# A change to a kernel

A Trainium2 kernel in raw Bass. Each change is traced through the code before it is run; then its result is given, and at the end why.

## The inputs

From the reference program:

~~~python
kernel_name = 'mk_gnn_preln_d1_gnn_r64_0878eb'
_drawn_inputs = setup_inputs
def setup_inputs(seed: int=0):
    np.random.seed(seed)
    _w = jnp.asarray
    def _rec_inputs():
        import jax
        import jax.numpy as jnp
        _gk = jax.random.key(seed)
        x = -0.000202 + 1 * jax.random.normal(jax.random.fold_in(_gk, 1), (100000, 64), jnp.float32)
        src = jax.random.randint(jax.random.fold_in(_gk, 2), (25000,), 0, 100000, jnp.int32)
        dst = jax.random.randint(jax.random.fold_in(_gk, 3), (25000,), 0, 100000, jnp.int32)
        _o = jnp.argsort(dst, stable=True)
        src = src[_o]
        dst = dst[_o]
        edge_attr_32 = 0.000189758 + 1.00013 * jax.random.normal(jax.random.fold_in(_gk, 11), (25000, 32), jnp.float32)
        return (x, src, dst, edge_attr_32)
    x, src, dst, edge_attr_32 = _rec_inputs()
    def _L0_gnn_setup():
        import jax, jax.numpy as jnp
        import numpy as np
        N_NODES = 100000
        N_EDGES = 25000
        NODE_F = 64
        EDGE_F = 32
        BN_EPS = 1e-05
        key = jax.random.key(seed)
        ks = jax.random.split(key, 8)
        in_dim = 2 * NODE_F + EDGE_F
        scale = 1.0 / np.sqrt(in_dim)
        return {'node_attrs': jax.random.normal(ks[0], (N_NODES, NODE_F), jnp.float32), 'edge_index': jax.random.randint(ks[1], (2, N_EDGES), 0, N_NODES, jnp.int64), 'edge_attrs': jax.random.normal(ks[2], (N_EDGES, EDGE_F), jnp.float32), 'W_f': jax.random.normal(ks[3], (in_dim, NODE_F), jnp.float32) * scale, 'b_f': jnp.zeros((NODE_F,), jnp.float32), 'W_s': jax.random.normal(ks[4], (in_dim, NODE_F), jnp.float32) * scale, 'b_s': jnp.zeros((NODE_F,), jnp.float32), 'gamma': jnp.ones((NODE_F,), jnp.float32), 'beta': jnp.zeros((NODE_F,), jnp.float32)}
    _L0_gnn_all = _L0_gnn_setup()
    _L0_gnn_in = {k: v for k, v in _L0_gnn_all.items() if k in ('W_f', 'b_f', 'W_s', 'b_s', 'gamma', 'beta')}
    del _L0_gnn_all
    return {'x': x, 'src': src, 'dst': dst, 'edge_attr_32': edge_attr_32, 'L0_gnn_W_f': _L0_gnn_in['W_f'], 'L0_gnn_b_f': _L0_gnn_in['b_f'], 'L0_gnn_W_s': _L0_gnn_in['W_s'], 'L0_gnn_b_s': _L0_gnn_in['b_s'], 'L0_gnn_gamma': _L0_gnn_in['gamma'], 'L0_gnn_beta': _L0_gnn_in['beta']}
def setup_inputs(seed=0):
    import zlib
    import numpy as np
    out = dict(_drawn_inputs(seed))
    spreads = {'L0_gnn_b_f': (0.0, 0.8),
     'L0_gnn_b_s': (0.0, 0.8),
     'L0_gnn_gamma': (1.0, 0.2),
     'L0_gnn_beta': (0.0, 0.1)}
    factors = {}
    for name, (base, spread) in spreads.items():
        noise = np.random.default_rng([zlib.crc32(name.encode()), seed]).standard_normal(out[name].shape)
        drawn = base * np.exp(spread * noise) if base else spread * noise
        out[name] = jnp.asarray(drawn.astype(out[name].dtype))
    for name, factor in factors.items():
        out[name] = (out[name] * factor).astype(out[name].dtype)
    return out
~~~

## The kernel

This version passes the check below. Parts that the changes do not touch are left out, as marked.

~~~python
from contextlib import ExitStack
import concourse.bass as bass
from concourse import mybir
F32 = mybir.dt.float32
BF16 = mybir.dt.bfloat16
I32 = mybir.dt.int32
ALU = mybir.AluOpType
ACT = mybir.ActivationFunctionType
AX = mybir.AxisListType
P = 128
NODES, EDGES, F, EF = 100000, 25000, 64, 32
EPS = 1e-5
TILES = 4
PAIRS = TILES // 2
GATHERED = 2 * TILES
BULK = 16
ROWS = GATHERED + BULK
E_COLS = EDGES // P
E_REST = EDGES - P * E_COLS
ALL_TILES = E_COLS + 1
GROUPS = ALL_TILES // TILES
LAST = GROUPS - 1
N_ROWS = NODES // P
N_REST = NODES - P * N_ROWS
LAST_ROWS = N_ROWS - BULK * LAST
UNROLL = 6
ITERS = LAST // UNROLL
SLOTS = 3
SPILL = 17
KEPT_ROWS = (GROUPS - SPILL) * BULK
ACC_LAG = 5
DUMP = 3 * P
assert ALL_TILES == TILES * GROUPS and ITERS * UNROLL == LAST and UNROLL % SLOTS == 0
assert 0 < LAST_ROWS < BULK
S_BLK = 64
K_BLK = 64
BLOCKS = [(r, min(S_BLK, SPILL * BULK - r)) for r in range(0, SPILL * BULK, S_BLK)]
SPILLED_BLOCKS = len(BLOCKS)
BLOCKS += [(r, min(K_BLK, N_ROWS - r)) for r in range(SPILL * BULK, N_ROWS, K_BLK)]
NB = len(BLOCKS)
M_BUFS = 4
SQ_ROWS = 16
SQ_BUFS = 3
Y_ROWS = 32
BANK_ROWS = 8
SPLIT = 3
class Group:
    def __init__(self, it, off):
        self.it, self.off = it, off
    def back(self, n):
        return Group(self.it, self.off - n)
    @property
    def known(self):
        return isinstance(self.it, int)
    @property
    def n(self):
        return self.it * UNROLL + self.off
    def slot(self, ring):
        return self.off % ring
    def uses(self, ring):
        return self.it * (UNROLL // ring) + self.off // ring
    def exists(self):
        return not self.known or 0 <= self.n < GROUPS
def wait_group(eng, sem, g, per=1):
    if not g.known or g.n >= 0:
        eng.wait_ge(sem, per * (g.n + 1) if per > 1 else g.n + 1)
def run_groups(eng, step, extra):
    for u in range(UNROLL):
        step(Group(0, u))
    with eng.Fori(1, ITERS) as it:
        for u in range(UNROLL):
            step(Group(it, u))
    for u in range(1 + extra):
        step(Group(ITERS, u))
def build(nc, x, src, dst, ea, w_f, b_f, w_s, b_s, gamma, beta, out, msgs, y_spill):
    x_rows = x[0:P * N_ROWS, :].rearrange("(p r) f -> p r f", p=P)
    ea_tiles = ea[0:P * E_COLS, :].rearrange("(p t) f -> p t f", p=P)
    m_rows = msgs[0:P * N_ROWS, :].rearrange("(p r) f -> p r f", p=P)
    out_rows = out[0:P * N_ROWS, :].rearrange("(p r) f -> p r f", p=P)
    with ExitStack() as outer:
        def sem(name):
            return outer.enter_context(nc.semaphore(name))
        def keep(name, shape, dt=F32):
            return outer.enter_context(nc.sbuf_tensor(name, shape, dt))
        y_kept = keep("y_kept", [P, KEPT_ROWS, F])
        ones = keep("ones", [P, P])
        ident = keep("ident", [P, P])
        eps_col = keep("eps_col", [P, 1])
        one_col = keep("one_col", [P, 1])
        msg_sum = keep("msg_sum", [P, F])
        stage_one(nc, sem, x, src, dst, ea, w_f, b_f, w_s, b_s, msgs, y_spill,
                  x_rows, ea_tiles, m_rows, y_kept, ones, ident, eps_col, one_col, msg_sum)
        stage_two(nc, sem, msgs, y_spill, gamma, beta, out, m_rows, out_rows,
                  y_kept, ones, ident, eps_col, msg_sum)
def stage_one(nc, sem, x, src, dst, ea, w_f, b_f, w_s, b_s, msgs, y_spill,
              x_rows, ea_tiles, m_rows, y_kept, ones, ident, eps_col, one_col, msg_sum):
    with ExitStack() as ctx:
        def sb(name, shape, dt=F32):
            return ctx.enter_context(nc.sbuf_tensor(name, shape, dt))
        def ps(name, shape):
            return ctx.enter_context(nc.psum_tensor(name, shape, F32))
# ... lines 102 to 113 left out
        xg = sb("xg", [P, SLOTS, ROWS, F])
        eas = sb("eas", [P, SLOTS, TILES, EF])
        xc = sb("xc", [P, 2, ROWS, F])
        sq = sb("sq", [P, ROWS, F])
        row_sum = sb("row_sum", [P, ROWS])
        row_ssq = sb("row_ssq", [P, ROWS])
        row_lnv = sb("row_lnv", [P, ROWS])
        row_rstd = sb("row_rstd", [P, ROWS])
# ... lines 122 to 128 left out
        before = sb("before", [P, PAIRS, 2, P])
# ... lines 130 to 146 left out
        prep = sem("prep")
        zeros_set = sem("zeros_set")
        table_zeroed = sem("table_zeroed")
        loaded = [sem(f"loaded{i}") for i in range(SLOTS)]
        gathered = [sem(f"gathered{i}") for i in range(SLOTS)]
        staged = sem("staged")
        gathers_begun = sem("gathers_begun")
        own_staged = sem("own_staged")
        summed = sem("summed")
        centred = sem("centred")
        squared = sem("squared")
        ssq_done = sem("ssq_done")
        lnv_done = sem("lnv_done")
        rstd_done = sem("rstd_done")
        h_done = sem("h_done")
        y_done = sem("y_done")
        spilled = sem("spilled")
        ea_turned = sem("ea_turned")
        ea_copied = sem("ea_copied")
        z_turned = sem("z_turned")
# ... lines 167 to 182 left out
        slots_free = sem("slots_free")
        sum_started = sem("sum_started")
        sum_kept = sem("sum_kept")
        LOADS = 2
        LAST_LOADS = 5
        block = ctx.enter_context(nc.Block())
        @block.sync
        def _(sp):
            for c, v in enumerate((src, dst)):
                sp.dma_start(ids[:, c, 0:E_COLS],
                             v[0:P * E_COLS].rearrange("(p t) -> p t", p=P)).then_inc(ids_loaded, 16)
                sp.dma_start(ids[0:E_REST, c, E_COLS:ALL_TILES],
                             v[P * E_COLS:EDGES].rearrange("(p t) -> p t", t=1)).then_inc(ids_loaded, 16)
                sp.dma_start(ids[E_REST:P, c, E_COLS:ALL_TILES],
                             v[0:P - E_REST].rearrange("(p t) -> p t", t=1)).then_inc(ids_loaded, 16)
            def load(g):
                s = g.slot(SLOTS)
                wait_group(sp, y_done, g.back(SLOTS))
                wait_group(sp, ea_turned, g.back(SLOTS))
                if g.known and g.n == LAST:
                    sp.dma_start(xg[:, s, GATHERED:GATHERED + LAST_ROWS, :],
                                 x_rows[:, BULK * LAST:N_ROWS, :]).then_inc(loaded[s], 16)
                    sp.dma_start(xg[0:N_REST, s, GATHERED + LAST_ROWS, :],
                                 x[P * N_ROWS:NODES, :]).then_inc(loaded[s], 16)
                    sp.dma_start(eas[:, s, 0:TILES - 1, :],
                                 ea_tiles[:, E_COLS - TILES + 1:E_COLS, :]).then_inc(loaded[s], 16)
                    sp.dma_start(eas[0:E_REST, s, TILES - 1, :],
                                 ea[P * E_COLS:EDGES, :]).then_inc(loaded[s], 16)
                    sp.dma_start(eas[E_REST:P, s, TILES - 1, :],
                                 ea[0:P - E_REST, :]).then_inc(loaded[s], 16)
                elif not g.known or g.n < LAST:
                    sp.dma_start(xg[:, s, GATHERED:ROWS, :],
                                 x_rows[:, bass.ds(g.n * BULK, BULK), :]).then_inc(loaded[s], 16)
                    sp.dma_start(eas[:, s, :, :],
                                 ea_tiles[:, bass.ds(g.n * TILES, TILES), :]).then_inc(loaded[s], 16)
            run_groups(sp, load, 0)
        @block.gpsimd
        def _(pool):
            pool.sem_inc(slots_free, PAIRS * UNROLL - 1)
            pool.memset(ident[:, :], 0.0).then_inc(masks_set, 1)
            pool.memset(earlier[:, :], 1.0).then_inc(masks_set, 1)
            pool.wait_ge(masks_set, 2)
            pool.affine_select(out=ident[:, :], in_=ident[:, :], compare_op=ALU.not_equal, fill=1.0,
                               base=0, pattern=[[-1, P]], channel_multiplier=1).then_inc(masks_made, 1)
            pool.affine_select(out=earlier[:, :], in_=earlier[:, :], compare_op=ALU.is_gt, fill=0.0,
                               base=0, pattern=[[1, P]], channel_multiplier=-1).then_inc(masks_made, 1)
            def gather(g, q):
                s = g.slot(SLOTS)
                for j in (2 * q, 2 * q + 1):
                    for c in range(2):
                        pool.indirect_dma_start(
                            xg[:, s, 2 * j + c, :], None, x,
                            bass.IndirectOffsetOnAxis(ap=gidx[:, g.slot(UNROLL), c, j:j + 1], axis=0),
                        ).then_inc(gathered[s], 16)
            def accumulate(g, q):
                if g.known:
                    pairs = g.n * PAIRS + q
                    if pairs:
                        pool.wait_ge(accumulated, 32 * pairs)
                else:
                    pool.wait_ge(accumulated, 32 * PAIRS * g.n + 32 * q)
                pool.sem_inc(slots_free, 1)
                for j in (2 * q, 2 * q + 1):
                    pool.indirect_dma_start(
                        msgs, bass.IndirectOffsetOnAxis(ap=target[:, g.slot(UNROLL), j:j + 1], axis=0),
                        comb[:, g.slot(UNROLL), j, :], None, compute_op=ALU.add,
                    ).then_inc(accumulated, 16)
            def step(g):
                old = g.back(ACC_LAG)
                if g.known and g.n == ACC_LAG:
                    pool.wait_ge(table_zeroed, 16 * (UNROLL + 2))
                if not g.known or g.n < GROUPS:
                    wait_group(pool, staged, g)
                    wait_group(pool, centred, g.back(SLOTS))
                    pool.sem_inc(gathers_begun, 1)
                    gather(g, 0)
                if old.exists():
                    wait_group(pool, comb_copied, old)
                    wait_group(pool, target_done, old)
                    accumulate(old, 0)
                if not g.known or g.n < GROUPS:
                    gather(g, 1)
                if old.exists():
                    accumulate(old, 1)
            for u in range(UNROLL):
                step(Group(0, u))
            with pool.Fori(1, ITERS) as it:
                for u in range(UNROLL):
                    step(Group(it, u))
            for u in range(1 + ACC_LAG):
                step(Group(ITERS, u))
            pool.wait_ge(accumulated, 16 * ALL_TILES)
        @block.vector
        def _(dve):
# ... lines 277 to 281 left out
            dve.memset(one_col[:, :], 1.0)
            dve.memset(eps_col[:, :], EPS).then_inc(consts, 1)
            dve.wait_ge(masks_made, 2)
            dve.tensor_reduce(small[:, 0:1], earlier[:, :], AX.X, ALU.add).then_inc(prep, 1)
            dve.wait_ge(prep, 1)
            for j in range(TILES):
# ... lines 288 to 296 left out
            dve.tensor_scalar(src_f[:, E_COLS:ALL_TILES], small[:, 3:4], small[:, 1:2], small[:, 2:3],
                              ALU.mult, ALU.add).then_inc(prep, 1)
            dve.wait_ge(prep, 4)
            dve.tensor_copy(own[:, 0, :], src_f[:, 0:TILES]).then_inc(own_staged, 1)
            def stage_indices(g):
                dve.tensor_copy(gidx[:, g.slot(UNROLL), :, :],
                                ids[:, :, bass.ds(g.n * TILES, TILES)]).then_inc(staged, 1)
                wait_group(dve, target_done, g.back(UNROLL))
                dve.tensor_copy(own[:, g.slot(UNROLL), :],
                                src_f[:, bass.ds(g.n * TILES, TILES)]).then_inc(own_staged, 1)
            def sums(g):
                s = g.slot(SLOTS)
                dve.wait_ge(gathered[s], 16 * GATHERED * g.uses(SLOTS) + 16 * GATHERED)
                extra = 16 * (LAST_LOADS - LOADS) if g.known and g.n == LAST else 0
                dve.wait_ge(loaded[s], 16 * LOADS * g.uses(SLOTS) + 16 * LOADS + extra)
                wait_group(dve, centred, g.back(1))
                dve.tensor_reduce(row_sum[:, :], xg[:, s, :, :], AX.X, ALU.add).then_inc(summed, 1)
            def centre(g):
                wait_group(dve, summed, g)
                wait_group(dve, z_turned, g.back(2))
                wait_group(dve, y_done, g.back(2))
                dve.scalar_tensor_tensor(
                    out=xc[:, g.slot(2), :, :], in0=row_sum[:, :].unsqueeze(2).to_broadcast([P, ROWS, F]),
                    scalar=-1.0 / F, in1=xg[:, g.slot(SLOTS), :, :], op0=ALU.mult, op1=ALU.add,
                ).then_inc(centred, 1)
            def sum_squares(g):
                wait_group(dve, squared, g)
                wait_group(dve, lnv_done, g.back(1))
                dve.tensor_reduce(row_ssq[:, :], sq[:, :, :], AX.X, ALU.add).then_inc(ssq_done, 1)
            def same_source(g):
                wait_group(dve, src_spread, g)
                wait_group(dve, comb_done, g.back(1))
                cols = own[:, g.slot(UNROLL), :].rearrange("p (q b) -> p q b", q=PAIRS)
                for q in range(PAIRS):
                    ins = dve.tensor_tensor(
                        same[:, q, :, :],
                        ps_src[:, 2 * q:2 * q + 2, :].rearrange("p a i -> p (a i)").unsqueeze(1)
                        .to_broadcast([P, 2, 2 * P]),
                        cols[:, q, :].unsqueeze(2).to_broadcast([P, 2, 2 * P]), ALU.is_equal)
                ins.then_inc(same_done, 1)
                wait_group(dve, same_done, g)
                for a in range(2):
                    ins = dve.tensor_tensor(before[:, :, a, :], same[:, :, a, a * P:(a + 1) * P],
                                            earlier[:, :].unsqueeze(1).to_broadcast([P, PAIRS, P]), ALU.mult)
                ins.then_inc(before_done, 1)
            def targets(g):
                wait_group(dve, comb_done, g)
                rows = own[:, g.slot(UNROLL), :]
                wait_group(dve, moved_done, g.back(1))
                dve.tensor_tensor(gap[:, :], dump_row[:, :], rows, ALU.subtract).then_inc(gap_done, 1)
                wait_group(dve, gap_done, g)
                wait_group(dve, target_done, g.back(1))
                dve.scalar_tensor_tensor(out=moved[:, :], in0=ps_n[:, :], scalar=0.0, in1=gap[:, :],
                                         op0=ALU.is_gt, op1=ALU.mult).then_inc(moved_done, 1)
                wait_group(dve, moved_done, g)
                wait_group(dve, slots_free, g, PAIRS)
                dve.tensor_tensor(target[:, g.slot(UNROLL), :], moved[:, :], rows, ALU.add).then_inc(target_done, 1)
            def softplus(g):
                wait_group(dve, spl_done, g)
                wait_group(dve, msg_done, g.back(1))
                wait_group(dve, gate_done, g.back(1))
                dve.scalar_tensor_tensor(out=soft[:, :, :], in0=ps_v[g.slot(2)][:, :, :], scalar=0.0, in1=spl[:, :, :],
                                         op0=ALU.max, op1=ALU.add).then_inc(soft_done, 1)
            def normalise(g):
                wait_group(dve, rstd_done, g)
                h = xc[:, g.slot(2), :, :]
                dve.scalar_tensor_tensor(out=h, in0=h, scalar=0.0,
                                         in1=row_rstd[:, :].unsqueeze(2).to_broadcast([P, ROWS, F]),
                                         op0=ALU.max, op1=ALU.mult).then_inc(h_done, 1)
            def residual(g, spill):
                wait_group(dve, h_done, g)
                if not spill:
                    dve.wait_ge(spilled, 16 * SPILL)
                row = g.n * BULK - (0 if spill else SPILL * BULK)
                dve.tensor_tensor(y_kept[:, bass.ds(row, BULK), :], xc[:, g.slot(2), GATHERED:ROWS, :],
                                  xg[:, g.slot(SLOTS), GATHERED:ROWS, :], ALU.add).then_inc(y_done, 1)
            def message(g):
                wait_group(dve, gate_done, g)
                wait_group(dve, comb_done, g.back(1))
                dve.tensor_tensor(msg[:, :, :], gate[:, :, :], soft[:, :, F:2 * F], ALU.mult).then_inc(msg_done, 1)
            def step(g, spill):
                now = not g.known or g.n < GROUPS
                if g.back(3).exists():
                    message(g.back(3))
                if now and not (g.known and g.n == LAST):
                    stage_indices(g.back(-1))
                if g.back(1).exists():
                    sum_squares(g.back(1))
                if now:
                    sums(g)
                    centre(g)
                if g.back(1).exists():
                    normalise(g.back(1))
                    residual(g.back(1), spill)
                if g.back(2).exists():
                    same_source(g.back(2))
                    softplus(g.back(2))
                if g.back(3).exists():
                    targets(g.back(3))
# ... lines 396 to 398 left out
            dve.tensor_scalar(w_e[:, :, 0:F], w_e[:, :, 0:F], -1.0, None, ALU.mult)
            dve.tensor_scalar(b_row[:, :, 0:F], b_row[:, :, 0:F], -1.0, None, ALU.mult).then_inc(prep, 1)
            for u in range(1, UNROLL):
                step(Group(0, u), True)
            first_kept = (SPILL + 1) // UNROLL
            with dve.Fori(1, first_kept) as it:
                for u in range(UNROLL):
                    step(Group(it, u), True)
            with dve.Fori(first_kept, ITERS) as it:
                for u in range(UNROLL):
                    step(Group(it, u), False)
            for u in range(4):
                step(Group(ITERS, u), False)
        @block.scalar
        def _(act):
            act.wait_ge(zeros_set, 1)
            whole = N_ROWS // BULK * BULK
            def zero_table(u):
                n = whole // UNROLL
                act.dma_start(m_rows[:, u * n:(u + 1) * n, :].rearrange("p (n r) f -> p n (r f)", r=BULK),
                              zeros[:, :].unsqueeze(1).to_broadcast([P, n // BULK, BULK * F])
                              ).then_inc(table_zeroed, 16)
                if u == UNROLL - 1:
                    act.dma_start(m_rows[:, whole:N_ROWS, :],
                                  zeros[:, 0:(N_ROWS - whole) * F].rearrange("p (r f) -> p r f", f=F)
                                  ).then_inc(table_zeroed, 16)
                    rest = (N_REST + DUMP) // 32
                    act.dma_start(msgs[P * N_ROWS:NODES + DUMP, :].rearrange("(p r) f -> p (r f)", p=32),
                                  zeros[0:32, 0:rest * F]).then_inc(table_zeroed, 16)
            act.wait_ge(consts, 1)
            def square(g):
                wait_group(act, centred, g)
                wait_group(act, ssq_done, g.back(1))
                act.activation(sq[:, :, :], xc[:, g.slot(2), :, :], ACT.Square).then_inc(squared, 1)
            def rstd(g):
                wait_group(act, ssq_done, g)
                wait_group(act, rstd_done, g.back(1))
                act.activation(row_lnv[:, :], row_ssq[:, :], ACT.Ln, bias=eps_col[:, 0:1],
                               scale=1.0 / F).then_inc(lnv_done, 1)
                wait_group(act, lnv_done, g)
                wait_group(act, h_done, g.back(1))
                act.activation(row_rstd[:, :], row_lnv[:, :], ACT.Exp, scale=-0.5).then_inc(rstd_done, 1)
            def gates(g):
                wait_group(act, soft_done, g)
                wait_group(act, msg_done, g.back(1))
                act.activation(gate[:, :, :], soft[:, :, 0:F], ACT.Exp, scale=-1.0).then_inc(gate_done, 1)
            def copy_turned(g):
                wait_group(act, ea_turned, g)
                wait_group(act, v_done, g.back(1))
                act.activation(ea_t[:, :], ps_e[:, :], ACT.Copy).then_inc(ea_copied, 1)
                wait_group(act, z_turned, g)
                act.activation(z_t[:, :, :], ps_z[:, :, :], ACT.Copy).then_inc(z_copied, 1)
            def softplus_log(g):
                wait_group(act, v_done, g)
                wait_group(act, soft_done, g.back(1))
                act.activation(spl[:, :, :], ps_v[g.slot(2)][:, :, :], ACT.Abs).then_inc(spl_steps, 1)
                act.wait_ge(spl_steps, 2 * g.n + 1)
                act.activation(spl[:, :, :], spl[:, :, :], ACT.Exp, scale=-1.0).then_inc(spl_steps, 1)
                act.wait_ge(spl_steps, 2 * g.n + 2)
                act.activation(spl[:, :, :], spl[:, :, :], ACT.Ln, bias=one_col[:, 0:1]).then_inc(spl_done, 1)
            def copy_comb(g):
                wait_group(act, comb_done, g)
                wait_group(act, slots_free, g, PAIRS)
                act.activation(comb[:, g.slot(UNROLL), :, :], ps_c[:, :, :], ACT.Copy).then_inc(comb_copied, 1)
            def spill(g):
                wait_group(act, y_done, g)
                act.dma_start(y_spill[:, bass.ds(g.n * BULK, BULK), :],
                              y_kept[:, bass.ds(g.n * BULK, BULK), :]).then_inc(spilled, 16)
            def step(g, spills):
                if g.back(1).exists():
                    rstd(g.back(1))
                if g.back(2).exists():
                    softplus_log(g.back(2))
                if not g.known or g.n < GROUPS:
                    square(g)
                if g.back(1).exists():
                    copy_turned(g.back(1))
                if g.back(2).exists():
                    gates(g.back(2))
                if g.back(3).exists():
                    copy_comb(g.back(3))
                if spills and g.back(1).exists():
                    spill(g.back(1))
            zero_table(0)
            act.wait_ge(w_cleared, 1)
# ... lines 484 to 491 left out
                if u:
                    zero_table(u)
                step(Group(0, u), True)
            first_kept = (SPILL + 1) // UNROLL
            with act.Fori(1, first_kept) as it:
                for u in range(UNROLL):
                    step(Group(it, u), True)
            with act.Fori(first_kept, ITERS) as it:
                for u in range(UNROLL):
                    step(Group(it, u), False)
            for u in range(4):
                step(Group(ITERS, u), False)
            act.activation(msg_sum[:, :], ps_sum[:, :], ACT.Copy).then_inc(sum_kept, 1)
            act.wait_ge(spilled, 16 * SPILL)
        @block.tensor
        def _(pe):
# ... lines 508 to 510 left out
            pe.matmul(ps_sum[:, :], zeros[:, 0:P], zeros[:, 0:F], start=True, stop=True,
                      skip_group_check=True).then_inc(sum_started, 1)
            def turn_edges(g):
                extra = 16 * (LAST_LOADS - LOADS) if g.known and g.n == LAST else 0
                pe.wait_ge(loaded[g.slot(SLOTS)], 16 * LOADS * g.uses(SLOTS) + 16 * LOADS + extra)
                wait_group(pe, ea_copied, g.back(1))
                pe.transpose(ps_e[:, :], eas[:, g.slot(SLOTS), :, :].rearrange("p t f -> p (t f)"),
                             ident[:, :]).then_inc(ea_turned, 1)
            def spread_sources(g):
                wait_group(pe, same_done, g.back(1))
                wait_group(pe, own_staged, g)
                for j in range(TILES):
                    ins = pe.matmul(ps_src[:, j, :], own[:, g.slot(UNROLL), j:j + 1].to_broadcast([P, P]),
                                    ident[:, :], start=True, stop=True)
                ins.then_inc(src_spread, 1)
            def turn_z(g):
                wait_group(pe, h_done, g)
                wait_group(pe, z_copied, g.back(1))
                for j in range(TILES):
                    ins = pe.transpose(ps_z[:, j, :],
                                       xc[:, g.slot(2), 2 * j:2 * j + 2, :].rearrange("p c f -> p (c f)"),
                                       ident[:, :])
                ins.then_inc(z_turned, 1)
            def products(g):
                wait_group(pe, soft_done, g.back(2))
# ... lines 536 to 567 left out
            def step(g):
                if g.back(3).exists():
                    combine(g.back(3))
                if g.back(1).exists():
                    turn_edges(g.back(1))
                    turn_z(g.back(1))
                    products(g.back(1))
                    spread_sources(g.back(1))
            run_groups(pe, step, 3)
def stage_two(nc, sem, msgs, y_spill, gamma, beta, out, m_rows, out_rows, y_kept, ones, ident, eps_col, msg_sum):
    with ExitStack() as ctx:
        def sb(name, shape, dt=F32):
            return ctx.enter_context(nc.sbuf_tensor(name, shape, dt))
# ... lines 581 to 590 left out
        scale = sb("scale", [P, F])
# ... lines 592 to 596 left out
        ps_all = ctx.enter_context(nc.psum_tensor("ps_all", [P, 2 * Y_ROWS, F], F32))
# ... lines 598 to 627 left out
        def buf_of(i):
            return order[i] % M_BUFS if i < M_BUFS else order[i % M_BUFS] % M_BUFS
        def loads_of(i):
            b = buf_of(i)
            return len([k for k in range(NB) if k % M_BUFS == b]) + len(
                [k for k in range(M_BUFS, i + 1) if buf_of(k) == b])
        def stores_of(i):
            return len([k for k in range(i + 1) if buf_of(k) == buf_of(i)])
        def y_of(b):
            r0, n = BLOCKS[b]
            if b >= SPILLED_BLOCKS:
                return y_kept[:, r0 - SPILL * BULK:r0 - SPILL * BULK + n, :]
            return y_kept[:, b * S_BLK:b * S_BLK + n, :]
# ... lines 641 to 648 left out
        def sums_of(i):
            return len([k for k, _, _ in y_parts if k <= i])
        block = ctx.enter_context(nc.Block())
        @block.sync
        def _(sp):
            for b, (r0, n) in enumerate(BLOCKS):
                if b >= M_BUFS:
                    sp.wait_ge(block_squared, b - M_BUFS + 1)
                sp.dma_start(m_buf[:, b % M_BUFS, 0:n, :], m_rows[:, r0:r0 + n, :]).then_inc(m_loaded[b % M_BUFS], 16)
            sp.dma_start(m_rest[:, :], msgs[P * N_ROWS:NODES, :]).then_inc(rest_loaded, 16)
            sp.dma_start(gam[:, :], gamma.rearrange("(a f) -> a f", a=1).to_broadcast([P, F])).then_inc(affine_loaded, 16)
            sp.dma_start(bet[:, :], beta.rearrange("(a f) -> a f", a=1).to_broadcast([P, F])).then_inc(affine_loaded, 16)
            for i in range(M_BUFS, NB):
                b = order[i]
                r0, n = BLOCKS[b]
                if b < SPILLED_BLOCKS:
                    sp.wait_ge(y_summed, sums_of(takes[b]))
                    sp.dma_start(y_of(b), y_spill[:, r0:r0 + n, :]).then_inc(y_loaded[b], 16)
                sp.wait_ge(stored[buf_of(i)], 16 * stores_of(i - M_BUFS))
                sp.dma_start(m_buf[:, buf_of(i), 0:n, :], m_rows[:, r0:r0 + n, :]).then_inc(m_loaded[buf_of(i)], 16)
        @block.scalar
        def _(act):
            for k, (b, r, n) in enumerate(parts):
                if r == 0:
                    act.wait_ge(m_loaded[b % M_BUFS], 16 * (b // M_BUFS + 1))
                if k >= SQ_BUFS:
                    act.wait_ge(part_added, k - SQ_BUFS + 1)
                ins = act.activation(ps_sq[k % SQ_BUFS][:, 0:n, :], m_buf[:, b % M_BUFS, r:r + n, :], ACT.Square)
                ins.then_inc(part_squared, 1)
                if r + n == BLOCKS[b][1]:
                    act.wait_ge(part_squared, k + 1)
                    act.sem_inc(block_squared, 1)
            act.wait_ge(rest_loaded, 16)
            act.wait_ge(part_added, len(parts) - SQ_BUFS + 1)
            act.activation(ps_sq[len(parts) % SQ_BUFS][0:N_REST, 0, :], m_rest[:, :], ACT.Square).then_inc(part_squared, 1)
            act.wait_ge(var_ready, 1)
            act.activation(lnv[:, :], var[:, :], ACT.Ln, bias=eps_col[:, 0:1]).then_inc(ln_ready, 1)
            act.wait_ge(ln_ready, 1)
            act.activation(var[:, :], lnv[:, :], ACT.Exp, scale=-0.5).then_inc(rstd_ready, 1)
            for i, b in enumerate(order):
                r0, n = BLOCKS[b]
                act.wait_ge(added, sums_of(i))
                act.dma_start(out_rows[:, r0:r0 + n, :], m_buf[:, buf_of(i), 0:n, :]).then_inc(stored[buf_of(i)], 16)
            act.wait_ge(rest_done, 3)
            act.dma_start(out[P * N_ROWS:NODES, :], m_rest[:, :]).then_inc(rest_stored, 16)
            for k in range(M_BUFS):
                last = max(i for i in range(NB) if buf_of(i) == k)
                act.wait_ge(stored[k], 16 * stores_of(last))
            act.wait_ge(rest_stored, 16)
        @block.tensor
        def _(pe):
            pe.wait_ge(acc_reduced, 1)
            pe.matmul(ps_tot, ones[:, :], sq_row[:, :], start=True, stop=True).then_inc(total_ready, 1)
            pe.wait_ge(split_done, SPLIT + 1)
            for k, (i, r, n) in enumerate(y_parts):
                b = order[i]
                if b < SPILLED_BLOCKS:
                    pe.wait_ge(y_loaded[b], 16)
                if k >= 2:
                    pe.wait_ge(added, k - 1)
                for c in range(0, n, BANK_ROWS):
                    w = min(BANK_ROWS, n - c)
                    to = ps_y[k % 2][:, c:c + w, :].rearrange("p r f -> p (r f)")
                    pe.matmul(to, ident[:, :], y_of(b)[:, r + c:r + c + w, :].rearrange("p r f -> p (r f)"),
                              start=True, stop=False)
                    ins = pe.matmul(to, ones_b[:, :], shift_rows[0:SPLIT, 0:w, :].rearrange("p r f -> p (r f)"),
                                    start=False, stop=True)
                ins.then_inc(y_summed, 1)
# ... lines 717 to 786 left out
_INS = ["x", "src", "dst", "edge_attr_32", "L0_gnn_W_f", "L0_gnn_b_f", "L0_gnn_W_s", "L0_gnn_b_s",
        "L0_gnn_gamma", "L0_gnn_beta"]
def kernel(**inputs):
# ... lines 790 to 794 left out
    for name in _INS:
        a = _np.ascontiguousarray(inputs[name])
        arrays[f"in_{name}_dram"] = a
        args.append(nc.dram_tensor(f"in_{name}_dram", a.shape, mybir.dt.from_np(a.dtype), kind="ExternalInput").ap())
    out = nc.dram_tensor("out_dram", (NODES, F), F32, kind="ExternalOutput").ap()
    msgs = nc.dram_tensor("msgs_dram", (NODES + DUMP, F), F32, kind="Internal").ap()
    y_spill = nc.dram_tensor("y_spill_dram", (P, SPILL * BULK, F), F32, kind="Internal").ap()
# ... lines 802 to 805 left out
~~~

## The check

Each version is built for the chip and then run in the instruction-level simulator with its race detector on. The run must end, and the outputs must be finite and agree with the reference within bounds. A version can fail by a data race, a semaphore race, a deadlock, NaN or inf, wrong values, a read of memory that it has not written, or a refusal by the build. The simulator fills memory that was never written with NaN and refuses most reads of bytes that still belong to an earlier tile.

## Change 1, to the kernel above

~~~diff
--- before.py
+++ after.py
@@ -25,8 +25,10 @@
 LAST_ROWS = N_ROWS - BULK * LAST
 UNROLL = 6
 ITERS = LAST // UNROLL
+SKEW = UNROLL - 1
+STEPS = GROUPS + SKEW
 SLOTS = 3
-SPILL = 17
+SPILL = 18
 KEPT_ROWS = (GROUPS - SPILL) * BULK
 ACC_LAG = 5
 DUMP = 3 * P
@@ -61,16 +63,26 @@
         return self.it * (UNROLL // ring) + self.off // ring
     def exists(self):
         return not self.known or 0 <= self.n < GROUPS
+    def nodes(self):
+        return not self.known or SKEW <= self.n < STEPS
+    @property
+    def first_row(self):
+        return 0 if self.exists() else GATHERED
+    @property
+    def end_row(self):
+        return ROWS if self.nodes() else GATHERED
 def wait_group(eng, sem, g, per=1):
     if not g.known or g.n >= 0:
         eng.wait_ge(sem, per * (g.n + 1) if per > 1 else g.n + 1)
+def in_steps(g):
+    return not g.known or 0 <= g.n < STEPS
 def run_groups(eng, step, extra):
     for u in range(UNROLL):
         step(Group(0, u))
     with eng.Fori(1, ITERS) as it:
         for u in range(UNROLL):
             step(Group(it, u))
-    for u in range(1 + extra):
+    for u in range(GROUPS - LAST + extra):
         step(Group(ITERS, u))
 def build(nc, x, src, dst, ea, w_f, b_f, w_s, b_s, gamma, beta, out, msgs, y_spill):
     x_rows = x[0:P * N_ROWS, :].rearrange("(p r) f -> p r f", p=P)
@@ -147,7 +159,8 @@
         prep = sem("prep")
         zeros_set = sem("zeros_set")
         table_zeroed = sem("table_zeroed")
-        loaded = [sem(f"loaded{i}") for i in range(SLOTS)]
+        x_loaded = [sem(f"x_loaded{i}") for i in range(SLOTS)]
+        ea_loaded = [sem(f"ea_loaded{i}") for i in range(SLOTS)]
         gathered = [sem(f"gathered{i}") for i in range(SLOTS)]
         staged = sem("staged")
         gathers_begun = sem("gathers_begun")
@@ -183,8 +196,7 @@
         slots_free = sem("slots_free")
         sum_started = sem("sum_started")
         sum_kept = sem("sum_kept")
-        LOADS = 2
-        LAST_LOADS = 5
+        X_LAST, EA_LAST = 2, 3
         block = ctx.enter_context(nc.Block())
         @block.sync
         def _(sp):
@@ -195,27 +207,36 @@
                              v[P * E_COLS:EDGES].rearrange("(p t) -> p t", t=1)).then_inc(ids_loaded, 16)
                 sp.dma_start(ids[E_REST:P, c, E_COLS:ALL_TILES],
                              v[0:P - E_REST].rearrange("(p t) -> p t", t=1)).then_inc(ids_loaded, 16)
-            def load(g):
-                s = g.slot(SLOTS)
+            def load_nodes(g):
+                slot = g.slot(SLOTS)
                 wait_group(sp, y_done, g.back(SLOTS))
+                if g.known and g.n == STEPS - 1:
+                    sp.dma_start(xg[:, slot, GATHERED:GATHERED + LAST_ROWS, :],
+                                 x_rows[:, BULK * LAST:N_ROWS, :]).then_inc(x_loaded[slot], 16)
+                    sp.dma_start(xg[0:N_REST, slot, GATHERED + LAST_ROWS, :],
+                                 x[P * N_ROWS:NODES, :]).then_inc(x_loaded[slot], 16)
+                else:
+                    sp.dma_start(xg[:, slot, GATHERED:ROWS, :],
+                                 x_rows[:, bass.ds((g.n - SKEW) * BULK, BULK), :]).then_inc(x_loaded[slot], 16)
+            def load_edges(g):
+                slot = g.slot(SLOTS)
                 wait_group(sp, ea_turned, g.back(SLOTS))
                 if g.known and g.n == LAST:
-                    sp.dma_start(xg[:, s, GATHERED:GATHERED + LAST_ROWS, :],
-                                 x_rows[:, BULK * LAST:N_ROWS, :]).then_inc(loaded[s], 16)
-                    sp.dma_start(xg[0:N_REST, s, GATHERED + LAST_ROWS, :],
-                                 x[P * N_ROWS:NODES, :]).then_inc(loaded[s], 16)
-                    sp.dma_start(eas[:, s, 0:TILES - 1, :],
-                                 ea_tiles[:, E_COLS - TILES + 1:E_COLS, :]).then_inc(loaded[s], 16)
-                    sp.dma_start(eas[0:E_REST, s, TILES - 1, :],
-                                 ea[P * E_COLS:EDGES, :]).then_inc(loaded[s], 16)
-                    sp.dma_start(eas[E_REST:P, s, TILES - 1, :],
-                                 ea[0:P - E_REST, :]).then_inc(loaded[s], 16)
-                elif not g.known or g.n < LAST:
-                    sp.dma_start(xg[:, s, GATHERED:ROWS, :],
-                                 x_rows[:, bass.ds(g.n * BULK, BULK), :]).then_inc(loaded[s], 16)
-                    sp.dma_start(eas[:, s, :, :],
-                                 ea_tiles[:, bass.ds(g.n * TILES, TILES), :]).then_inc(loaded[s], 16)
-            run_groups(sp, load, 0)
+                    sp.dma_start(eas[:, slot, 0:TILES - 1, :],
+                                 ea_tiles[:, E_COLS - TILES + 1:E_COLS, :]).then_inc(ea_loaded[slot], 16)
+                    sp.dma_start(eas[0:E_REST, slot, TILES - 1, :],
+                                 ea[P * E_COLS:EDGES, :]).then_inc(ea_loaded[slot], 16)
+                    sp.dma_start(eas[E_REST:P, slot, TILES - 1, :],
+                                 ea[0:P - E_REST, :]).then_inc(ea_loaded[slot], 16)
+                else:
+                    sp.dma_start(eas[:, slot, :, :],
+                                 ea_tiles[:, bass.ds(g.n * TILES, TILES), :]).then_inc(ea_loaded[slot], 16)
+            def load(g):
+                if g.nodes():
+                    load_nodes(g)
+                if g.exists():
+                    load_edges(g)
+            run_groups(sp, load, SKEW)
         @block.gpsimd
         def _(pool):
             pool.sem_inc(slots_free, PAIRS * UNROLL - 1)
@@ -305,24 +326,30 @@
                 dve.tensor_copy(own[:, g.slot(UNROLL), :],
                                 src_f[:, bass.ds(g.n * TILES, TILES)]).then_inc(own_staged, 1)
             def sums(g):
-                s = g.slot(SLOTS)
-                dve.wait_ge(gathered[s], 16 * GATHERED * g.uses(SLOTS) + 16 * GATHERED)
-                extra = 16 * (LAST_LOADS - LOADS) if g.known and g.n == LAST else 0
-                dve.wait_ge(loaded[s], 16 * LOADS * g.uses(SLOTS) + 16 * LOADS + extra)
+                slot, rows = g.slot(SLOTS), slice(g.first_row, g.end_row)
+                if g.exists():
+                    dve.wait_ge(gathered[slot], 16 * GATHERED * g.uses(SLOTS) + 16 * GATHERED)
+                if g.nodes():
+                    extra = 16 * (X_LAST - 1) if g.known and g.n == STEPS - 1 else 0
+                    dve.wait_ge(x_loaded[slot], 16 * (g.uses(SLOTS) - len(range(slot, SKEW, SLOTS))) + 16 + extra)
                 wait_group(dve, centred, g.back(1))
-                dve.tensor_reduce(row_sum[:, :], xg[:, s, :, :], AX.X, ALU.add).then_inc(summed, 1)
+                dve.tensor_reduce(row_sum[:, rows], xg[:, slot, rows, :], AX.X, ALU.add).then_inc(summed, 1)
             def centre(g):
                 wait_group(dve, summed, g)
-                wait_group(dve, z_turned, g.back(2))
+                if g.back(2).exists():
+                    wait_group(dve, z_turned, g.back(2))
                 wait_group(dve, y_done, g.back(2))
+                rows = slice(g.first_row, g.end_row)
                 dve.scalar_tensor_tensor(
-                    out=xc[:, g.slot(2), :, :], in0=row_sum[:, :].unsqueeze(2).to_broadcast([P, ROWS, F]),
-                    scalar=-1.0 / F, in1=xg[:, g.slot(SLOTS), :, :], op0=ALU.mult, op1=ALU.add,
+                    out=xc[:, g.slot(2), rows, :],
+                    in0=row_sum[:, rows].unsqueeze(2).to_broadcast([P, g.end_row - g.first_row, F]),
+                    scalar=-1.0 / F, in1=xg[:, g.slot(SLOTS), rows, :], op0=ALU.mult, op1=ALU.add,
                 ).then_inc(centred, 1)
             def sum_squares(g):
                 wait_group(dve, squared, g)
                 wait_group(dve, lnv_done, g.back(1))
-                dve.tensor_reduce(row_ssq[:, :], sq[:, :, :], AX.X, ALU.add).then_inc(ssq_done, 1)
+                rows = slice(g.first_row, g.end_row)
+                dve.tensor_reduce(row_ssq[:, rows], sq[:, rows, :], AX.X, ALU.add).then_inc(ssq_done, 1)
             def same_source(g):
                 wait_group(dve, src_spread, g)
                 wait_group(dve, comb_done, g.back(1))
@@ -359,15 +386,20 @@
                                          op0=ALU.max, op1=ALU.add).then_inc(soft_done, 1)
             def normalise(g):
                 wait_group(dve, rstd_done, g)
-                h = xc[:, g.slot(2), :, :]
+                rows = slice(g.first_row, g.end_row)
+                h = xc[:, g.slot(2), rows, :]
                 dve.scalar_tensor_tensor(out=h, in0=h, scalar=0.0,
-                                         in1=row_rstd[:, :].unsqueeze(2).to_broadcast([P, ROWS, F]),
+                                         in1=row_rstd[:, rows].unsqueeze(2)
+                                         .to_broadcast([P, g.end_row - g.first_row, F]),
                                          op0=ALU.max, op1=ALU.mult).then_inc(h_done, 1)
             def residual(g, spill):
+                if not g.nodes():
+                    dve.sem_inc(y_done, 1)
+                    return
                 wait_group(dve, h_done, g)
                 if not spill:
                     dve.wait_ge(spilled, 16 * SPILL)
-                row = g.n * BULK - (0 if spill else SPILL * BULK)
+                row = (g.n - SKEW) * BULK - (0 if spill else SPILL * BULK)
                 dve.tensor_tensor(y_kept[:, bass.ds(row, BULK), :], xc[:, g.slot(2), GATHERED:ROWS, :],
                                   xg[:, g.slot(SLOTS), GATHERED:ROWS, :], ALU.add).then_inc(y_done, 1)
             def message(g):
@@ -375,17 +407,16 @@
                 wait_group(dve, comb_done, g.back(1))
                 dve.tensor_tensor(msg[:, :, :], gate[:, :, :], soft[:, :, F:2 * F], ALU.mult).then_inc(msg_done, 1)
             def step(g, spill):
-                now = not g.known or g.n < GROUPS
                 if g.back(3).exists():
                     message(g.back(3))
-                if now and not (g.known and g.n == LAST):
+                if g.back(-1).exists():
                     stage_indices(g.back(-1))
-                if g.back(1).exists():
+                if in_steps(g.back(1)):
                     sum_squares(g.back(1))
-                if now:
+                if in_steps(g):
                     sums(g)
                     centre(g)
-                if g.back(1).exists():
+                if in_steps(g.back(1)):
                     normalise(g.back(1))
                     residual(g.back(1), spill)
                 if g.back(2).exists():
@@ -400,14 +431,14 @@
             dve.tensor_scalar(b_row[:, :, 0:F], b_row[:, :, 0:F], -1.0, None, ALU.mult).then_inc(prep, 1)
             for u in range(1, UNROLL):
                 step(Group(0, u), True)
-            first_kept = (SPILL + 1) // UNROLL
+            first_kept = (SPILL + 1 + SKEW) // UNROLL
             with dve.Fori(1, first_kept) as it:
                 for u in range(UNROLL):
                     step(Group(it, u), True)
             with dve.Fori(first_kept, ITERS) as it:
                 for u in range(UNROLL):
                     step(Group(it, u), False)
-            for u in range(4):
+            for u in range(STEPS - LAST + 1):
                 step(Group(ITERS, u), False)
         @block.scalar
         def _(act):
@@ -429,15 +460,17 @@
             def square(g):
                 wait_group(act, centred, g)
                 wait_group(act, ssq_done, g.back(1))
-                act.activation(sq[:, :, :], xc[:, g.slot(2), :, :], ACT.Square).then_inc(squared, 1)
+                rows = slice(g.first_row, g.end_row)
+                act.activation(sq[:, rows, :], xc[:, g.slot(2), rows, :], ACT.Square).then_inc(squared, 1)
             def rstd(g):
                 wait_group(act, ssq_done, g)
                 wait_group(act, rstd_done, g.back(1))
-                act.activation(row_lnv[:, :], row_ssq[:, :], ACT.Ln, bias=eps_col[:, 0:1],
+                rows = slice(g.first_row, g.end_row)
+                act.activation(row_lnv[:, rows], row_ssq[:, rows], ACT.Ln, bias=eps_col[:, 0:1],
                                scale=1.0 / F).then_inc(lnv_done, 1)
                 wait_group(act, lnv_done, g)
                 wait_group(act, h_done, g.back(1))
-                act.activation(row_rstd[:, :], row_lnv[:, :], ACT.Exp, scale=-0.5).then_inc(rstd_done, 1)
+                act.activation(row_rstd[:, rows], row_lnv[:, rows], ACT.Exp, scale=-0.5).then_inc(rstd_done, 1)
             def gates(g):
                 wait_group(act, soft_done, g)
                 wait_group(act, msg_done, g.back(1))
@@ -462,14 +495,15 @@
                 act.activation(comb[:, g.slot(UNROLL), :, :], ps_c[:, :, :], ACT.Copy).then_inc(comb_copied, 1)
             def spill(g):
                 wait_group(act, y_done, g)
-                act.dma_start(y_spill[:, bass.ds(g.n * BULK, BULK), :],
-                              y_kept[:, bass.ds(g.n * BULK, BULK), :]).then_inc(spilled, 16)
+                row = (g.n - SKEW) * BULK
+                act.dma_start(y_spill[:, bass.ds(row, BULK), :],
+                              y_kept[:, bass.ds(row, BULK), :]).then_inc(spilled, 16)
             def step(g, spills):
-                if g.back(1).exists():
+                if in_steps(g.back(1)):
                     rstd(g.back(1))
                 if g.back(2).exists():
                     softplus_log(g.back(2))
-                if not g.known or g.n < GROUPS:
+                if in_steps(g):
                     square(g)
                 if g.back(1).exists():
                     copy_turned(g.back(1))
@@ -477,7 +511,7 @@
                     gates(g.back(2))
                 if g.back(3).exists():
                     copy_comb(g.back(3))
-                if spills and g.back(1).exists():
+                if spills and g.back(1).nodes():
                     spill(g.back(1))
             zero_table(0)
             act.wait_ge(w_cleared, 1)
@@ -492,14 +526,14 @@
                 if u:
                     zero_table(u)
                 step(Group(0, u), True)
-            first_kept = (SPILL + 1) // UNROLL
+            first_kept = (SPILL + 1 + SKEW) // UNROLL
             with act.Fori(1, first_kept) as it:
                 for u in range(UNROLL):
                     step(Group(it, u), True)
             with act.Fori(first_kept, ITERS) as it:
                 for u in range(UNROLL):
                     step(Group(it, u), False)
-            for u in range(4):
+            for u in range(STEPS - LAST):
                 step(Group(ITERS, u), False)
             act.activation(msg_sum[:, :], ps_sum[:, :], ACT.Copy).then_inc(sum_kept, 1)
             act.wait_ge(spilled, 16 * SPILL)
@@ -511,8 +545,8 @@
             pe.matmul(ps_sum[:, :], zeros[:, 0:P], zeros[:, 0:F], start=True, stop=True,
                       skip_group_check=True).then_inc(sum_started, 1)
             def turn_edges(g):
-                extra = 16 * (LAST_LOADS - LOADS) if g.known and g.n == LAST else 0
-                pe.wait_ge(loaded[g.slot(SLOTS)], 16 * LOADS * g.uses(SLOTS) + 16 * LOADS + extra)
+                extra = 16 * (EA_LAST - 1) if g.known and g.n == LAST else 0
+                pe.wait_ge(ea_loaded[g.slot(SLOTS)], 16 * g.uses(SLOTS) + 16 + extra)
                 wait_group(pe, ea_copied, g.back(1))
                 pe.transpose(ps_e[:, :], eas[:, g.slot(SLOTS), :, :].rearrange("p t f -> p (t f)"),
                              ident[:, :]).then_inc(ea_turned, 1)
~~~

### Trace

1. The hunks in order.
 - Constants: SKEW=5 and STEPS=54 are new; SPILL goes from 17 to 18, so `y_kept` has KEPT_ROWS=31*16=496 rows.
 - Group: `nodes()`, `first_row`, `end_row` and `in_steps` are new; `run_groups` runs `GROUPS - LAST + extra` tail steps.
 - Semaphores: `loaded` splits into `x_loaded[3]` and `ea_loaded[3]`.
 - Sync: `load_nodes` and `load_edges`, `run_groups(sp, load, SKEW)`.
 - Vector: sums, centre, sum_squares and normalise take row slices of `xg`, `xc`, `row_sum`, `row_ssq`, `sq`, `row_rstd`; residual gets a `sem_inc(y_done, 1)` branch and a shifted row; the step conditions, `first_kept` and the tail count (STEPS-LAST+1) change.
 - Scalar: square and rstd take slices, spill rows shift, step conditions, `first_kept` and the tail count (STEPS-LAST) change.
 - Tensor: turn_edges waits on `ea_loaded`.

2. Constants: E_COLS=195, ALL_TILES=196, GROUPS=49, LAST=48, N_ROWS=781, LAST_ROWS=13, ITERS=8. The dynamic loops cover steps 6 to 47. Edge work belongs to steps 0..48, node work to steps 5..53. For a step in the loops `nodes()` and `exists()` are true; the lowest `back(1)` there is step 5, a node step, so full slices agree with what was written.

3. Do the `x_loaded` waits match? `len(range(slot, 5, 3))` is 2, 2, 1 for slots 0, 1, 2. Step 5: slot 2, uses 1, wait 16*(1-1)+16=16, first load. Step 6: slot 0, uses 2, wait 16. Step 24: slot 0, uses 8, wait 16*6+16=112; loads at 6,9,..,24 are seven, 112. Step 53: slot 2, uses 17, 16*16+16+16=288; seventeen loads with one extra DMA give 18*16=288. They match.

4. Do the `ea_loaded` waits match? Step 0: 16. Step 48: slot 0, uses 16, 256+16+32=304; sixteen single loads plus three DMAs are 19*16=304. A slot's next load waits for `ea_turned` of three steps earlier, and that transpose already waited for the full count, so no two generations of increments are in flight together. The same holds for `x_loaded` through `y_done`.

5. Source rows: step 5 loads rows 0..15; step 52 loads 47*16=752..767; step 53 takes the last branch, rows 768..780 plus 32 partitions of the rest. Sync's tail is range(1+5), steps 48..53, so all are issued.

6. Does the `sem_inc` on `y_done` release bytes early? It fires for steps 0..4 and does not wait for normalise. Step 3's `centre` waits `y_done` of step 1, but also `z_turned` of step 1, and `turn_z` waits `h_done`. Hence the `xc` rows 0..7 are ordered. The node rows of `xg` and `xc` have no users in steps 0..4, so `load_nodes(5)` to `load_nodes(7)` overwrite nothing live. All increments come from the vector queue, the five sequencer ones before the first instruction-attached one (value 6); the count has one meaning.

7. Is the edge-less tail ordered? `centre(51)` skips `z_turned(49)` and waits `y_done` >= 50, which is behind `h_done(49)`; nothing on PE reads those rows. `centre(50)` still waits `z_turned(48)`. The skip is sound.

8. Spill: `first_kept` = 24//6 = 4, so spill mode covers steps up to 23 and `residual` up to step 22, node group 17. Scalar spills `back(1)`=5..22, 18 DMAs, 16*18=288, equal to the wait. The first kept residual is step 23, row 18*16-288=0; the last is step 53, row 480..495, inside 496. In scalar step 23 the spill needs only `y_done(22)`, issued in vector step 23, ahead of the wait in vector step 24. No cycle is formed here.

9. Scratch tiles: `row_ssq` rows 8..23 are first read by rstd(5), after sum_squares(5) wrote them. `row_lnv` and `row_rstd` follow the same slice in one function. `sq` is written by square(5) with rows 0..23 before sum_squares(5). No unwritten bytes are read.

10. Tail of the vector engine: `for u in range(STEPS - LAST + 1)` is range(7), steps 48..54. In step 54, `in_steps(g)` is false, `in_steps(g.back(1))` is true for 53: sum_squares(53), normalise(53), residual(53). `normalise(53)` begins with `wait_group(dve, rstd_done, g)`, that is `rstd_done` >= 54.

11. Who gives the 54th `rstd_done`? Only `rstd` has `.then_inc(rstd_done, 1)`, and only the scalar `step` calls it, with `g.back(1)`. Scalar's tail is `for u in range(STEPS - LAST)` = range(6), u=0..5, steps 48..53. Step 53 runs rstd(52) and square(53). Then come the `msg_sum` activation and the wait on `spilled`. rstd(53) would need scalar step 54, which does not occur. The count of `rstd_done` is one per step 0..52, 53 in total.

12. Could the missing call sit elsewhere? The lines around scalar's step 0 are left out (484 to 491), but they precede the loops, while rstd(53) needs `ssq_done` >= 54, available only in vector step 54. The old tail used range(4), steps 48..51, and rstd(48) at step 49 was inside it; the new tail has one step too few.

13. Consequence: sum_squares(53) completes because `squared` reaches 54 and `lnv_done` reaches 53. After that, the vector engine waits for `rstd_done` >= 54 with the value at 53. It never reaches residual(53), nor the end of its block.

14. Others: combine is left out, products partly, and both keep their edge-only step range; nothing printed there adds to `rstd_done`. `y_kept` shrinks, so space is not a concern.

15. Weighing: the load counts, spill counts, slices and `y_done` branch all close. The missing scalar step is met on every schedule, at vector step 54, and no race or bad read was found before it. The forecast is a hang at normalise(53).

Verdict before the run: it deadlocks (chance of passing: 3 in 100).

### Result

The version deadlocked.

~~~text
DeadlockException: Deadlock detected!
simulate(): machine quiescent with 6 timeline(s) still parked — deadlock:
  The program has branches, so an instruction said to be still to come may never run.
  Core 0: DVE is stuck at I-2064 (TensorScalarPtr, kernel.py:391): rstd_done (Sem126) is 53 and must be >= 54. Everything found on this core that adds to it has run; ACT I-2833 (Activation, kernel.py:473) is the last in program order.
  Core 0: ACT is stuck at I-3524 (EventSemaphore, just before kernel.py:710): barrier_Pool_Activation_PE_DVE_SP_release (Sem97) is 0 and must be >= 1. PL I-3533 (EventSemaphore) would add 4, but comes 1 instruction after I-3532, where PL is stuck; 1 more instruction would add to it.
  Core 0: SP is stuck at I-3530 (EventSemaphore, just before kernel.py:691): barrier_Pool_Activation_PE_DVE_SP_release (Sem97) is 0 and must be >= 1. PL I-3533 (EventSemaphore) would add 4, but comes 1 instruction after I-3532, where PL is stuck; 1 more instruction would add to it.
  Core 0: PE is stuck at I-3526 (EventSemaphore, just before kernel.py:735): barrier_Pool_Activation_PE_DVE_SP_release (Sem97) is 0 and must be >= 1. PL I-3533 (EventSemaphore) would add 4, but comes 1 instruction after I-3532, where PL is stuck; 1 more instruction would add to it.
  Core 0: PL is stuck at I-3532 (EventSemaphore, just after kernel.py:267): barrier_Pool_Activation_PE_DVE_SP_gather (Sem96) is 3 and must be >= 4. DVE I-3527 (Drain, just before kernel.py:753) would add 1, but comes 4 instructions after I-2064, where DVE is stuck; 4 more instructions would add to it.
~~~

## Trying a fix

Steps 10 and 11 found this fault. The stuck TensorScalarPtr at kernel.py:391 is `normalise(53)`, needing `rstd_done` >= 54; the value is 53 because the scalar tail, `range(STEPS - LAST)`, stops at step 53. The other four engines wait only in the closing barrier.

~~~diff
--- before.py
+++ after.py
@@ -534,5 +534,5 @@
                 for u in range(UNROLL):
                     step(Group(it, u), False)
-            for u in range(STEPS - LAST):
+            for u in range(STEPS - LAST + 1):
                 step(Group(ITERS, u), False)
             act.activation(msg_sum[:, :], ps_sum[:, :], ACT.Copy).then_inc(sum_kept, 1)
~~~

Scalar step 54 adds only `rstd(53)`: `square` is outside the steps, the edge calls do not exist and spilling is off. Its waits need 54 of `ssq_done` and 53 each of `rstd_done` and `h_done`, all within reach, so `normalise(53)` and `residual(53)` can finish. No printed count changes. The remaining risk is the second stage, reached now for the first time with SPILL at 18, whose block order and takes are partly left out. Chance of passing: 88 in 100.

The patched version passed the check.

The run confirms that scalar step 54 was the missing piece and that the second stage passes with SPILL at 18; the patched version was not run on a chip. The patch cures the fault and gives up no overlap and no part of the change. The forecast's "No printed count changes" is false: the scalar tail goes from six steps to seven, and `rstd_done` and `lnv_done` each end one higher.

## Why change 1 failed

The deciding rule comes from the code's counts: a wait above the sum of all increments never passes. Before the change both tails were `range(4)`, the last `rstd` call, `rstd(48)`, fell at step 49, and the last scalar stage call, `copy_comb(48)`, fell at step 51, the last step of the tail. The Trainium skill's page "Debugging Trainium Hangs" lists unsatisfiable semaphore waits among the causes of hangs, so a chip would hang too; this was not run.

The trace in hindsight. The forecast of a deadlock was right. Steps 10 to 12 decided it, and step 13 named the same wait and values as the message. The result settles step 12's doubt about the unprinted scalar lines, because the message says that every adder it found to `rstd_done` had run. Step 14 rests partly on the left-out lines of combine and products. The patched version keeps the load counts, the `y_done` increments, the slices and the spill ranges of steps 3 to 9 unchanged and passes, which agrees with those steps in the simulator only.

To carry over. When a change adds pipeline steps to hand-unrolled tails on several engines, compute for each engine the last step at which every `g.back(k)` stage must still run. Then compare the total increments of each semaphore with the last wait on it.
